# A change to a kernel

A Trainium2 kernel in raw Bass. Each change is traced through the code before it is run; then its result is given, and at the end why.

## The inputs

From the reference program:

~~~python
kernel_name = 'mk_adj_preln_d1_adj_r2_1bc152'
_drawn_inputs = setup_inputs
def setup_inputs(seed: int=0):
    np.random.seed(seed)
    _w = jnp.asarray
    def _rec_inputs():
        import jax
        import jax.numpy as jnp
        _gk = jax.random.key(seed)
        x = -0.0002928 + 1 * jax.random.normal(jax.random.fold_in(_gk, 1), (4096, 256), jnp.float32)
        _w = (1.0 + jnp.arange(4096, dtype=jnp.float32)) ** (-0.5)
        _w = _w / _w.mean()
        _pij = jnp.clip(0.00195312 * _w[:, None] * _w[None, :], 0.0, 1.0)
        _a = jax.random.uniform(jax.random.fold_in(_gk, 2), (4096, 4096)) < _pij
        _a = jnp.logical_or(_a, jnp.swapaxes(_a, -1, -2))
        _a = jnp.logical_or(_a, jnp.eye(4096, dtype=bool))
        _af = _a.astype(jnp.float32)
        _af = _af * jax.random.uniform(jax.random.fold_in(_gk, 3), (4096, 4096), jnp.float32, 0.05, 5.41998)
        adj = _af
        return (x, adj)
    x, adj = _rec_inputs()
    def _L0_gnn_setup():
        import jax, jax.numpy as jnp
        import numpy as np
        N = 4096
        D = 256
        key = jax.random.key(seed)
        ks = jax.random.split(key, 6)
        s = 1.0 / np.sqrt(D)
        return {'x': jax.random.normal(ks[0], (N, D), jnp.float32), 'spatial_encoding': jax.random.normal(ks[1], (N, N), jnp.float32), 'edge_encoding': jax.random.normal(ks[2], (N, N), jnp.float32), 'Wq': jax.random.normal(ks[3], (D, D), jnp.float32) * s, 'bq': jnp.zeros((D,), jnp.float32), 'Wk': jax.random.normal(ks[4], (D, D), jnp.float32) * s, 'bk': jnp.zeros((D,), jnp.float32), 'Wv': jax.random.normal(ks[5], (D, D), jnp.float32) * s, 'bv': jnp.zeros((D,), jnp.float32)}
    _L0_gnn_all = _L0_gnn_setup()
    _L0_gnn_in = {k: v for k, v in _L0_gnn_all.items() if k in ('Wq', 'bq', 'Wk', 'bk', 'Wv', 'bv')}
    del _L0_gnn_all
    return {'x': x, 'adj': adj, 'L0_gnn_Wq': _L0_gnn_in['Wq'], 'L0_gnn_bq': _L0_gnn_in['bq'], 'L0_gnn_Wk': _L0_gnn_in['Wk'], 'L0_gnn_bk': _L0_gnn_in['bk'], 'L0_gnn_Wv': _L0_gnn_in['Wv'], 'L0_gnn_bv': _L0_gnn_in['bv']}
def setup_inputs(seed=0):
    import zlib
    import numpy as np
    out = dict(_drawn_inputs(seed))
    spreads = {'L0_gnn_bq': (0.0, 0.71), 'L0_gnn_bk': (0.0, 0.8), 'L0_gnn_bv': (0.0, 0.1)}
    factors = {}
    for name, (base, spread) in spreads.items():
        noise = np.random.default_rng([zlib.crc32(name.encode()), seed]).standard_normal(out[name].shape)
        drawn = base * np.exp(spread * noise) if base else spread * noise
        out[name] = jnp.asarray(drawn.astype(out[name].dtype))
    for name, factor in factors.items():
        out[name] = (out[name] * factor).astype(out[name].dtype)
    return out
~~~

## The kernel

This version passes the check below. Lines that stand in the diff are not repeated here, as marked.

~~~python
import concourse.bass as bass
from concourse import mybir
from contextlib import ExitStack
def graph_attention_kernel(nc, x_groups, adj_units, w_pack, b_pack, bv, out):
    f32 = mybir.dt.float32
    f32r = mybir.dt.float32r
    ALU = mybir.AluOpType
    ACT = mybir.ActivationFunctionType
    AX = mybir.AxisListType
    P = 128
    D = 256
    DB = D // P
    GROUPS, _, GT, _ = x_groups.shape
    TILES = GROUPS * GT
    BLOCKS, UNITS = adj_units.shape[0], adj_units.shape[1]
    QB = adj_units.shape[4]
    QS = QB // P
# ... lines 18 to 24 stand in the diff
    EPS = 1e-5
    QSCALE = 0.5 * float(D) ** -0.5
    WB = 2 * DB * D + DB * D
    VW = D + 2
    ctx = ExitStack()
    with ctx:
        def sb(name, shape, dt=f32, within=ctx):
            return within.enter_context(nc.sbuf_tensor(name, shape, dt))
        def sem(name):
            return ctx.enter_context(nc.semaphore(name))
        hT = sb("hT", [P, 2, DB, TILES * P], f32r)
        v = sb("v", [P, TILES, D + VW], f32r)
        qhl = sb("qhl", [P, 2, 2, DB, QB], f32r)
        G = sb("G", [P, 2, DB, D], f32r)
        ident = sb("ident", [P, P])
        bv_rows = sb("bv_rows", [P, D])
        acc = sb("acc", [P, BANK])
        row_max = sb("row_max", [P, QS])
        row_shift = sb("row_shift", [P, QS])
        max_rows = sb("max_rows", [P, QS, P])
        m_row = sb("m_row", [P, 2, QB])
        row_terms = sb("row_terms", [P, TILES])
        query_bias = sb("query_bias", [P, DB])
        term_bias = sb("term_bias", [P, 1])
        inv_sum = sb("inv_sum", [P, QS])
        ring_a = sb("ring_a", [P, FIRST, BANK])
# ... lines 51 to 65 stand in the diff
        p_hi = sb("p_hi", [P, PB, KT, QB], f32r)
        p_lo = sb("p_lo", [P, PB, KT, QB], f32r)
        x_res = sb("x_res", [P, QS, D])
        ps = ctx.enter_context(nc.psum_tensor("ps", [P, 8, BANK], f32))
        S_BANK, E_BANK, O_BANK, A_BANK, X_BANK = 0, 2, 4, 6, 7
        HT_BANK, V_BANKS = 2, (4, 6)
        wqk_nat = w_all[:, 0:2 * DB * D].rearrange("p (w o i) -> p w o i", w=2, o=DB)
        wv_nat = w_all[:, 2 * DB * D:WB].rearrange("p (i o) -> p i o", i=DB)
        bq_col = bias_cols[:, 0:DB]
        bk_pair = bias_cols[:, DB:3 * DB].rearrange("p (k n) -> p k n", k=DB)
        def slot(s):
            n = s % RING
# ... lines 78 to 91 stand in the diff
        s_zero = sem("ident_zeroed")
        s_ident = sem("ident_made")
        s_const = sem("constants_made")
        s_nhi = sem("wq_wk_hi_written")
        s_nlo = sem("wq_wk_lo_written")
        s_whi = sem("wv_hi_written")
        s_wlo = sem("wv_lo_written")
        s_bb = sem("bias_products_ready")
        s_g = sem("G_done")
        s_ghi = sem("G_hi_written")
        s_glo = sem("G_lo_written")
        s_bmm = sem("bias_terms_done")
        s_uhi = sem("wq_bk_hi_written")
        s_ulo = sem("wq_bk_lo_written")
        s_stat = sem("bn_stats_done")
# ... lines 107 to 113 stand in the diff
        s_vmm = sem("v_projected")
        s_vhi = sem("v_hi_written")
        s_vlo = sem("v_lo_written")
        s_qmm = sem("q_projected")
        s_qhi = sem("q_hi_written")
        s_qlo = sem("q_lo_written")
# ... lines 120 to 125 stand in the diff
        s_rows = sem("row_max_spread")
        s_bcast = sem("row_max_broadcast")
        s_m = sem("row_max_in_rows")
        s_sub = sem("max_subtracted")
        s_exp = sem("exp_written")
        s_phi = sem("p_hi_written")
        s_plo = sem("p_lo_written")
        s_pv = sem("pv_done")
        s_inv = sem("inv_sum_ready")
        s_xb = sem("x_res_biased")
        s_fin = sem("result_ready")
        block = ctx.enter_context(nc.Block())
        @block.sync
        def _(sp):
            def load_adj(s):
                if s >= RING:
                    sp.wait_ge(s_exp, s - RING + 1)
# ... lines 143 to 151 stand in the diff
                sp.dma_start(x_res[:, :, :], x_groups[b * QS // GT, :, b * QS % GT:b * QS % GT + QS])\
                    .then_inc(s_xr, 16)
# ... lines 154 to 166 stand in the diff
                load_adj(s)
            for g in range(2, GROUPS):
                load_x(g)
                load_adj(2 * g - 2)
# ... lines 171 to 180 stand in the diff
                    load_adj(s)
                b, u = (s - RING) // UNITS, (s - RING) % UNITS
                if b >= 1 and u == 2:
                    store(b - 1)
                if u == 4:
                    if b == 0:
                        sp.wait_ge(s_vmm, TILES // 2)
                    load_x_res(b)
            store(BLOCKS - 1)
            sp.wait_ge(s_out, 16 * BLOCKS)
        @block.gpsimd
        def _(pool):
            nc.gpsimd.memset(ident[:, :], 0.0).then_inc(s_zero, 1)
            pool.wait_ge(s_zero, 1)
            nc.gpsimd.affine_select(out=ident[:, :], in_=ident[:, :], compare_op=ALU.not_equal, fill=1.0,
                                    base=0, pattern=[[-1, P]], channel_multiplier=1).then_inc(s_ident, 1)
            nc.gpsimd.memset(minus_half[:, :], -0.5)
            nc.gpsimd.memset(ones[:, :], 1.0)
            nc.gpsimd.memset(v[:, :, D:VW].bitcast(f32), 1.0).then_inc(s_const, 1)
# ... lines 200 to 220 stand in the diff
                if u == 0:
                    pool.wait_ge(s_m, b + 1)
                m = m_row[:, b % 2].rearrange("p (one q) -> p one q", one=1).broadcast_to([P, KT, QB])
                nc.gpsimd.tensor_tensor(slot_tiles(w), slot_tiles(w), m, ALU.subtract).then_inc(s_sub, 1)
                if u == UNITS - 4:
                    pool.wait_ge(s_xr, 16 * (b + 1))
                    at = bv_rows[:, :].rearrange("p (one d) -> p one d", one=1).broadcast_to([P, QS, D])
                    nc.gpsimd.tensor_tensor(x_res[:, :, :], x_res[:, :, :], at, ALU.add).then_inc(s_xb, 1)
# ... lines 229 to 242 stand in the diff
                for ib in range(DB):
                    for a, c in ((0, 0), (0, 1), (1, 0)):
                        last = nc.tensor.matmul(dst, lhs(a, ib), rhs(c, ib), start=(n == 0), stop=(n == 3 * DB - 1))
                        n += 1
                return last
            def multiply_weights():
                pe.wait_ge(s_nlo, 2)
                for m in range(DB):
                    last = split_product(ps[:, V_BANKS[1], m * D:(m + 1) * D],
                                         lambda a, ob: wqk[:, 0, a, ob, m * P:(m + 1) * P],
# ... lines 253 to 258 stand in the diff
                                         bk_pair[:, ob, :], start=(ob == 0), stop=(ob == DB - 1))
                for m in range(DB):
                    for ob in range(DB):
                        nc.tensor.matmul(ps[:, V_BANKS[0], 2 * DB + m:2 * DB + m + 1],
                                         wqk_nat[:, 1, ob, m * P:(m + 1) * P],
                                         bq_col[:, ob:ob + 1], start=(ob == 0), stop=(ob == DB - 1))
                for ob in range(DB):
                    last = nc.tensor.matmul(ps[:, V_BANKS[0], 3 * DB:3 * DB + 1], ones[:, :],
                                            bias_products[:, ob:ob + 1], start=(ob == 0), stop=(ob == DB - 1))
                last.then_inc(s_bmm, 1)
            def project_q(b):
                if b == 1:
                    pe.wait_ge(s_qlo, 1)
                if b >= 2:
                    pe.wait_ge(s_red, b - 1)
                for ob in range(DB):
                    last = split_product(ps[:, X_BANK, ob * QB:(ob + 1) * QB],
                                         lambda a, ib: G[:, a, ib, ob * P:(ob + 1) * P],
                                         lambda a, ib: hT[:, a, ib, b * QB:(b + 1) * QB])
# ... lines 278 to 284 stand in the diff
                                         lambda a, ib: hT[:, a, ib, t * P:(t + 1) * P],
                                         lambda c, ib: wv_T[:, c, ib, :])
                last.then_inc(s_vmm, 1)
            def scores(s):
                b, u = s // UNITS, s % UNITS
                if u == 0:
                    pe.wait_ge(s_qlo, b + 1)
                if s >= 2:
                    pe.wait_ge(s_add, s - 1)
                for k in range(KT):
                    at = (KT * u + k) * P
                    last = split_product(ps[:, S_BANK + s % 2, k * QB:(k + 1) * QB],
                                         lambda a, ib: hT[:, a, ib, at:at + P],
# ... lines 298 to 310 stand in the diff
                for i in range(QS):
                    last = nc.tensor.transpose(ps[:, X_BANK, i * P:(i + 1) * P], max_rows[:, i, :], ident[:, :])
                last.then_inc(s_bcast, 1)
            def weigh_values(w):
                b, u = w // UNITS, w % UNITS
                if u == 0 and b > 0:
                    pe.wait_ge(s_fin, b)
                pe.wait_ge(s_plo, w + 1)
                for k in range(KT):
                    n = KT * u + k
                    for i in range(QS):
                        hi = p_hi[:, w % PB, k, i * P:(i + 1) * P]
                        lo = p_lo[:, w % PB, k, i * P:(i + 1) * P]
                        nc.tensor.matmul(ps[:, O_BANK + i, 0:VW], hi, v[:, n, 0:VW], start=(n == 0), stop=False)
                        nc.tensor.matmul(ps[:, O_BANK + i, 0:D], hi, v[:, n, VW:VW + D], start=False, stop=False)
                        last = nc.tensor.matmul(ps[:, O_BANK + i, 0:VW], lo, v[:, n, 0:VW], start=False,
                                                stop=(n == TILES - 1))
                last.then_inc(s_pv, 1)
# ... lines 329 to 351 stand in the diff
                if u == 0 and b <= BLOCKS:
                    turn_max(b - 1)
                if u == 1 and b <= BLOCKS:
# ... lines 355 to 372 stand in the diff
                    act.wait_ge(s_score, UNITS * (b - 1))
                for ob in range(DB):
                    nc.scalar.activation(qhl[:, b % 2, 0, ob, :], ps[:, X_BANK, ob * QB:(ob + 1) * QB], ACT.Identity,
# ... lines 376 to 383 stand in the diff
            act.wait_ge(s_wv, 16)
# ... lines 385 to 390 stand in the diff
            nc.scalar.mul(term_bias[:, :], ps[:, V_BANKS[0], 3 * DB:3 * DB + 1], QSCALE).then_inc(s_uhi, 1)
# ... lines 392 to 402 stand in the diff
                if w >= 2:
                    act.wait_ge(s_plo, w - 1)
                nc.scalar.activation(ps[:, E_BANK + w % 2, :], slot(w), ACT.Exp, scale=2.0).then_inc(s_exp, 1)
            def write_p_hi(w):
                act.wait_ge(s_exp, w + 1)
                if w >= PB:
                    act.wait_ge(s_pv, w - PB + 1)
                nc.scalar.copy(p_hi[:, w % PB], bank_tiles(E_BANK + w % 2)).then_inc(s_phi, 1)
# ... lines 411 to 445 stand in the diff
                    last = nc.vector.scalar_tensor_tensor(qhl[:, b % 2, 1, ob, :],
                                                          ps[:, X_BANK, ob * QB:(ob + 1) * QB],
# ... lines 448 to 458 stand in the diff
                nc.vector.tensor_tensor(slot(s), ps[:, S_BANK + s % 2, :], slot(s), ALU.add).then_inc(s_add, 1)
            def running_max(s):
                b, u = s // UNITS, s % UNITS
# ... lines 462 to 478 stand in the diff
                nc.vector.tensor_tensor(row_shift[:, :], row_max[:, :], term, ALU.add).then_inc(s_shift, 1)
                dve.wait_ge(s_shift, b + 1)
                wide = [a.rearrange("p (i one) -> p i one", one=1).broadcast_to([P, QS, P])
                        for a in (row_shift[:, :], term)]
                nc.vector.tensor_tensor(max_rows[:, :, :], wide[0], wide[1], ALU.subtract).then_inc(s_rows, 1)
            def write_p_lo(w):
                dve.wait_ge(s_phi, w + 1)
                nc.vector.tensor_tensor(p_lo[:, w % PB], bank_tiles(E_BANK + w % 2), p_hi[:, w % PB].bitcast(f32),
                                        ALU.subtract).then_inc(s_plo, 1)
            def finish(b):
                dve.wait_ge(s_pv, UNITS * (b + 1))
                nc.vector.reciprocal(inv_sum[:, :], ps[:, O_BANK:O_BANK + QS, D]).then_inc(s_inv, 1)
                dve.wait_ge(s_inv, b + 1)
                dve.wait_ge(s_xb, b + 1)
                for i in range(QS):
# ... lines 494 to 548 stand in the diff
                    q_lo(b + 1)
def kernel(**inputs):
    import numpy as np
    import concourse.bacc as bacc
    from concourse.bass_utils import run_bass_kernel_spmd
    P, QB, KT, GT = 128, 256, 2, 4
    x = np.asarray(inputs["x"])
    adj = np.asarray(inputs["adj"])
    n, d = x.shape
    wq, wk, wv = (np.asarray(inputs[f"L0_gnn_W{c}"]) for c in "qkv")
    bq, bk, bv = (np.asarray(inputs[f"L0_gnn_b{c}"]) for c in "qkv")
    def halves(a):
        return a.reshape(d // P, P, -1).transpose(1, 0, 2).reshape(P, -1)
    pad = np.zeros((P, d // P, 2), np.float32)
    pad[:, :, 0] = bk.reshape(d // P, P).T
    arrays = {
        "in_x": np.ascontiguousarray(x.reshape(-1, GT, P, d).transpose(0, 2, 1, 3)),
        "in_adj": np.ascontiguousarray(
            adj.reshape(n // QB, QB, n // (KT * P), KT, P).transpose(0, 2, 4, 3, 1)),
        "in_w": np.ascontiguousarray(np.concatenate(
            [halves(wq), halves(wk), halves(wv.T)], axis=1)),
        "in_b": np.ascontiguousarray(np.concatenate([bq.reshape(d // P, P).T, pad.reshape(P, -1)], axis=1)),
        "in_bv": np.ascontiguousarray(bv),
    }
    nc = bacc.Bacc("TRN2", target_bir_lowering=False, num_devices=1)
    args = [nc.dram_tensor(k, a.shape, mybir.dt.from_np(a.dtype), kind="ExternalInput").ap()
            for k, a in arrays.items()]
    out = nc.dram_tensor("out", [n // QB, P, QB // P, d], mybir.dt.float32, kind="ExternalOutput").ap()
    graph_attention_kernel(nc, *args, out)
    result = run_bass_kernel_spmd(nc, [arrays], core_ids=[0])
    return result.results[0]["out"].transpose(0, 2, 1, 3).reshape(n, d)
~~~

## The check

Each version is built for the chip and then run in the instruction-level simulator with its race detector on. The run must end, and the outputs must be finite and agree with the reference within bounds. A version can fail by a data race, a semaphore race, a deadlock, NaN or inf, wrong values, a read of memory that it has not written, or a refusal by the build. The simulator fills memory that was never written with NaN and refuses most reads of bytes that still belong to an earlier tile.

## Change 1, to the kernel above

~~~diff
--- before.py
+++ after.py
@@ -18,7 +18,10 @@
     KT = adj_units.shape[3]
     BANK = KT * QB
     STEPS = BLOCKS * UNITS
-    LAG = UNITS + 4
+    LAG = UNITS + 6
+    HOLD = (STEPS - 5,)
+    WARM = 14
+    XB = 3
     RING = 23
     PB = 3
     FIRST = UNITS
@@ -51,15 +54,21 @@
         with ExitStack() as early:
             wqk = sb("wqk", [P, 2, 2, DB, D], f32r, early)
             w_all = sb("w_all", [P, WB], f32, early)
+        with ExitStack() as later:
+            x_third = sb("x_third", [P, GT, D], f32, later)
+            sb("between", [P, 3, BANK], f32, later)
+            v_full = sb("v_full", [P, 2, 2, D], f32, later)
         ring_b = sb("ring_b", [P, RING - FIRST, BANK])
         with ExitStack() as prelude:
-            x_rows = sb("x_rows", [P, 2, GT, D], f32, prelude)
+            x_pair = sb("x_pair", [P, 2, GT, D], f32, prelude)
             wv_T = sb("wv_T", [P, 2, DB, VW], f32r, prelude)
             stats = sb("stats", [P, GT, 6], f32, prelude)
-            mean_var = sb("mean_var", [P, 2, GT, 2], f32, prelude)
+            mean_var = sb("mean_var", [P, XB, GT, 2], f32, prelude)
             var_eps = sb("var_eps", [P, GT], f32, prelude)
+            minus_mean = sb("minus_mean", [P, GT], f32, prelude)
             minus_half = sb("minus_half", [P, GT], f32, prelude)
-            rstd = sb("rstd", [P, 2, GT], f32, prelude)
+            rstd = sb("rstd", [P, XB, GT], f32, prelude)
+            offset = sb("offset", [P, XB, GT], f32, prelude)
             bias_cols = sb("bias_cols", [P, 3 * DB], f32, prelude)
             ones = sb("ones", [P, P], f32, prelude)
             bias_products = sb("bias_products", [P, DB], f32, prelude)
@@ -78,14 +87,18 @@
             return ring_a[:, n, :] if n < FIRST else ring_b[:, n - FIRST, :]
         def slot_tiles(s):
             return slot(s).rearrange("p (k q) -> p k q", k=KT)
+        def rows(g):
+            return x_third[:, :, :] if g % XB == 2 else x_pair[:, g % XB]
+        def due(s):
+            return None if s in HOLD else s - LAG - sum(h < s for h in HOLD)
         def bank_tiles(n):
             return ps[:, n, :].rearrange("p (k q) -> p k q", k=KT)
-        s_wqk = sem("wq_wk_loaded")
+        s_w = [sem(f"w{c}_loaded") for c in "qk"]
         s_wv = sem("wv_biases_loaded")
         s_bv = sem("bv_loaded")
         s_bc = sem("bias_columns_loaded")
         s_x0 = [sem(f"x_tile_loaded{j}") for j in range(GT)]
-        s_x = [sem(f"x_rows_loaded{b}") for b in range(2)]
+        s_x = [sem(f"x_rows_loaded{b}") for b in range(XB)]
         s_adj = [sem(f"adj_loaded{n}") for n in range(RING)]
         s_xr = sem("x_res_loaded")
         s_out = sem("out_stored")
@@ -107,7 +120,10 @@
         s_mv = sem("mean_var_ready")
         s_ve = sem("var_eps_ready")
         s_rstd = sem("rstd_ready")
+        s_off = sem("offset_ready")
         s_norm = sem("x_normalized")
+        s_norm2 = sem("x_tiles_2_3_normalized")
+        s_vfull = sem("v_copied")
         s_ht = sem("h_transposed")
         s_hhi = sem("h_hi_written")
         s_hlo = sem("h_lo_written")
@@ -120,6 +136,7 @@
         s_score = sem("scores_done")
         s_add = sem("logits_written")
         s_acc = sem("running_max_written")
+        s_cols = sem("key_halves_joined")
         s_turn = sem("max_turned")
         s_red = sem("row_max_reduced")
         s_shift = sem("row_max_shifted")
@@ -143,9 +160,11 @@
                 sp.dma_start(slot(s), adj_units[s // UNITS, s % UNITS].rearrange("p k q -> p (k q)"))\
                     .then_inc(s_adj[s % RING], 16)
             def load_x(g):
-                if g >= 2:
-                    sp.wait_ge(s_ht, DB * (g - 2) + DB)
-                sp.dma_start(x_rows[:, g % 2], x_groups[g]).then_inc(s_x[g % 2], 16)
+                if g == 2:
+                    sp.wait_ge(s_g, 1)
+                if g >= XB:
+                    sp.wait_ge(s_ht, DB * (g - XB + 1))
+                sp.dma_start(rows(g), x_groups[g]).then_inc(s_x[g % XB], 16)
             def load_x_res(b):
                 if b > 0:
                     sp.wait_ge(s_out, 16 * b)
@@ -154,13 +173,9 @@
             def store(b):
                 sp.wait_ge(s_fin, b + 1)
                 sp.dma_start(out[b], x_res[:, :, :]).then_inc(s_out, 16)
-            for j in range(2):
-                sp.dma_start(x_rows[:, 0, j], x_groups[0, :, j]).then_inc(s_x0[j], 16)
-            sp.dma_start(w_all[:, 0:2 * DB * D], w_pack[:, 0:2 * DB * D]).then_inc(s_wqk, 16)
-            for j in range(2, GT):
-                sp.dma_start(x_rows[:, 0, j], x_groups[0, :, j]).then_inc(s_x0[j], 16)
+            for j in range(GT):
+                sp.dma_start(rows(0)[:, j], x_groups[0, :, j]).then_inc(s_x0[j], 16)
             sp.dma_start(w_all[:, 2 * DB * D:], w_pack[:, 2 * DB * D:WB]).then_inc(s_wv, 16)
-            sp.dma_start(bias_cols[:, :], b_pack).then_inc(s_bc, 16)
             load_x(1)
             sp.dma_start(bv_rows[:, :], bass.AP(bv.tensor, 0, [[0, P], [1, D]])).then_inc(s_bv, 16)
             for s in range(2):
@@ -171,10 +186,13 @@
                 load_adj(2 * g - 1)
             for s in range(2 * GROUPS - 2, FIRST):
                 load_adj(s)
-            sp.wait_ge(s_ulo, 1)
             sp.wait_ge(s_glo, 1)
             sp.wait_ge(s_bmm, 1)
-            for s in range(FIRST, RING):
+            sp.wait_ge(s_ht, DB * (GROUPS - 2))
+            for s in range(FIRST, RING - 2):
+                load_adj(s)
+            sp.wait_ge(s_vlo, 2 * GROUPS)
+            for s in range(RING - 2, RING):
                 load_adj(s)
             for s in range(RING, STEPS + UNITS):
                 if s < STEPS:
@@ -200,21 +218,30 @@
             pool.wait_ge(s_const, 1)
             def make_rstd(g):
                 pool.wait_ge(s_mv, g + 1)
-                nc.gpsimd.tensor_scalar(var_eps[:, :], mean_var[:, g % 2, :, 1], EPS, 1.0, ALU.add, ALU.mult)\
+                nc.gpsimd.tensor_scalar(var_eps[:, :], mean_var[:, g % XB, :, 1], EPS, 1.0, ALU.add, ALU.mult)\
                     .then_inc(s_ve, 1)
-                pool.wait_ge(s_ve, g + 1)
-                nc.gpsimd.tensor_tensor(rstd[:, g % 2], var_eps[:, :], minus_half[:, :], ALU.pow).then_inc(s_rstd, 1)
-            def normalize(g):
+                if g > 0:
+                    pool.wait_ge(s_off, g)
+                nc.gpsimd.tensor_scalar(minus_mean[:, :], mean_var[:, g % XB, :, 0], -1.0, 0.0, ALU.mult, ALU.add)\
+                    .then_inc(s_ve, 1)
+                pool.wait_ge(s_ve, 2 * g + 2)
+                nc.gpsimd.tensor_tensor(rstd[:, g % XB], var_eps[:, :], minus_half[:, :], ALU.pow).then_inc(s_rstd, 1)
                 pool.wait_ge(s_rstd, g + 1)
-                for j in range(GT):
-                    last = nc.gpsimd.tensor_scalar(x_rows[:, g % 2, j], x_rows[:, g % 2, j],
-                                                   mean_var[:, g % 2, j, 0:1], rstd[:, g % 2, j:j + 1],
-                                                   ALU.subtract, ALU.mult)
-                last.then_inc(s_norm, 1)
+                nc.gpsimd.tensor_tensor(offset[:, g % XB], minus_mean[:, :], rstd[:, g % XB], ALU.mult)\
+                    .then_inc(s_off, 1)
+            def v_lo(g, pair):
+                pool.wait_ge(s_vhi, 2 * g + pair + 1)
+                t = GT * g + 2 * pair
+                nc.gpsimd.tensor_tensor(v[:, t:t + 2, VW:VW + D], v_full[:, pair], v[:, t:t + 2, 0:D].bitcast(f32),
+                                        ALU.subtract).then_inc(s_vlo, 1)
             make_rstd(0)
-            for g in range(1, GROUPS):
-                make_rstd(g)
-                normalize(g)
+            make_rstd(1)
+            make_rstd(2)
+            for g in range(GROUPS):
+                v_lo(g, 0)
+                v_lo(g, 1)
+                if g + XB < GROUPS:
+                    make_rstd(g + XB)
             pool.wait_ge(s_bv, 16)
             for w in range(STEPS):
                 b, u = w // UNITS, w % UNITS
@@ -229,14 +256,18 @@
         @block.tensor
         def _(pe):
             pe.wait_ge(s_ident, 1)
+            for _ in range(WARM):
+                nc.tensor.transpose(ps[:, X_BANK, 0:P], ident[:, :], ident[:, :])
             def transpose_h(g):
                 pe.wait_ge(s_norm, g + 1)
+                if g == 0:
+                    pe.wait_ge(s_norm2, 1)
                 for ib in range(DB):
                     if g > 0:
-                        pe.wait_ge(s_hlo, DB * (g - 1) + ib + 1)
+                        pe.wait_ge(s_hlo, g)
                     for j in range(GT):
                         last = nc.tensor.transpose(ps[:, HT_BANK + ib, j * P:(j + 1) * P],
-                                                   x_rows[:, g % 2, j, ib * P:(ib + 1) * P], ident[:, :])
+                                                   rows(g)[:, j, ib * P:(ib + 1) * P], ident[:, :])
                     last.then_inc(s_ht, 1)
             def split_product(dst, lhs, rhs):
                 n = 0
@@ -253,6 +284,7 @@
                                          lambda a, ob: wqk[:, 1, a, ob, :])
                 last.then_inc(s_g, 1)
                 pe.wait_ge(s_bb, 1)
+                pe.wait_ge(s_const, 1)
                 for m in range(DB):
                     for ob in range(DB):
                         nc.tensor.matmul(ps[:, V_BANKS[0], 2 * m:2 * m + 2], wqk_nat[:, 0, ob, m * P:(m + 1) * P],
@@ -278,7 +310,7 @@
                 last.then_inc(s_qmm, 1)
             def project_v(g, pair):
                 if g > 0:
-                    pe.wait_ge(s_vlo, 2 * (g - 1) + pair + 1)
+                    pe.wait_ge(s_vhi, 2 * (g - 1) + pair + 1)
                 for n in range(2):
                     t = GT * g + 2 * pair + n
                     last = split_product(ps[:, V_BANKS[pair] + n, 0:VW],
@@ -298,13 +330,12 @@
                                          lambda c, ib: qhl[:, b % 2, c, ib, :])
                 last.then_inc(s_score, 1)
             def turn_max(b):
-                pe.wait_ge(s_acc, b + 1)
+                pe.wait_ge(s_cols, b + 1)
                 if b + 1 < BLOCKS:
                     pe.wait_ge(s_qlo, b + 2)
                 for i in range(QS):
-                    for k in range(KT):
-                        last = nc.tensor.transpose(ps[:, X_BANK, (i * KT + k) * P:(i * KT + k + 1) * P],
-                                                   acc[:, k * QB + i * P:k * QB + (i + 1) * P], ident[:, :])
+                    last = nc.tensor.transpose(ps[:, X_BANK, i * P:(i + 1) * P], max_rows[:, i, :],
+                                               ident[:, :])
                 last.then_inc(s_turn, 1)
             def spread_max(b):
                 pe.wait_ge(s_rows, b + 1)
@@ -329,23 +360,26 @@
             multiply_weights()
             transpose_h(0)
             pe.wait_ge(s_glo, 1)
-            pe.wait_ge(s_hlo, DB)
+            pe.wait_ge(s_hlo, 1)
             project_q(0)
+            pe.wait_ge(s_ulo, 1)
+            project_v(0, 0)
             project_q(1)
-            pe.wait_ge(s_ulo, 1)
-            for g in range(GROUPS):
+            transpose_h(1)
+            scores(0)
+            pe.wait_ge(s_qlo, 2)
+            project_v(0, 1)
+            scores(1)
+            for g in range(1, GROUPS):
                 if g + 1 < GROUPS:
                     transpose_h(g + 1)
-                if g > 0:
-                    pe.wait_ge(s_hlo, DB * g + DB)
+                pe.wait_ge(s_hlo, g + 1)
                 project_v(g, 0)
                 scores(2 * g)
-                if g == 0:
-                    pe.wait_ge(s_qlo, 2)
                 project_v(g, 1)
                 scores(2 * g + 1)
             pe.wait_ge(s_vlo, 2 * GROUPS)
-            for s in range(FIRST, STEPS + LAG):
+            for s in range(FIRST, STEPS + LAG + len(HOLD)):
                 b, u = s // UNITS, s % UNITS
                 if s < STEPS:
                     scores(s)
@@ -355,18 +389,33 @@
                     spread_max(b - 1)
                 if u == UNITS // 2 and b + 1 < BLOCKS:
                     project_q(b + 1)
-                if s >= LAG:
-                    weigh_values(s - LAG)
+                if s not in HOLD and due(s) >= 0:
+                    weigh_values(due(s))
         @block.scalar
         def _(act):
-            act.wait_ge(s_wqk, 16)
             for w in range(2):
+                nc.scalar.dma_start(w_all[:, w * DB * D:(w + 1) * DB * D], w_pack[:, w * DB * D:(w + 1) * DB * D])\
+                    .then_inc(s_w[w], 16)
+            nc.scalar.dma_start(bias_cols[:, :], b_pack).then_inc(s_bc, 16)
+            for w in range(2):
+                act.wait_ge(s_w[w], 16)
                 nc.scalar.copy(wqk[:, w, 0], wqk_nat[:, w]).then_inc(s_nhi, 1)
             def h_hi(g):
-                for ib in range(DB):
-                    act.wait_ge(s_ht, DB * g + ib + 1)
-                    nc.scalar.activation(hT[:, 0, ib, g * GT * P:(g + 1) * GT * P], ps[:, HT_BANK + ib, :],
-                                         ACT.Relu).then_inc(s_hhi, 1)
+                if g == 0:
+                    for ib in range(DB):
+                        act.wait_ge(s_ht, ib + 1)
+                        last = nc.scalar.activation(hT[:, 0, ib, 0:GT * P], ps[:, HT_BANK + ib, :], ACT.Relu)
+                else:
+                    act.wait_ge(s_ht, DB * g + DB)
+                    last = nc.scalar.activation(hT[:, 0, :, g * GT * P:(g + 1) * GT * P],
+                                                ps[:, HT_BANK:HT_BANK + DB, :], ACT.Relu)
+                last.then_inc(s_hhi, 1)
+            def normalize(g, tiles):
+                act.wait_ge(s_off, g + 1)
+                for j in tiles:
+                    last = nc.scalar.activation(rows(g)[:, j], rows(g)[:, j], ACT.Identity,
+                                                bias=offset[:, g % XB, j:j + 1], scale=rstd[:, g % XB, j:j + 1])
+                return last
             def q_hi(b):
                 act.wait_ge(s_qmm, b + 1)
                 if b >= 2:
@@ -376,8 +425,11 @@
                                          bias=query_bias[:, ob:ob + 1]).then_inc(s_qhi, 1)
             def v_hi(g, pair):
                 act.wait_ge(s_vmm, 2 * g + pair + 1)
+                if g > 0:
+                    act.wait_ge(s_vlo, 2 * (g - 1) + pair + 1)
                 t = GT * g + 2 * pair
                 at = ps[:, V_BANKS[pair]:V_BANKS[pair] + 2, :]
+                nc.scalar.copy(v_full[:, pair], at[:, :, 0:D])
                 nc.scalar.copy(v[:, t:t + 2, 0:D], at[:, :, 0:D])
                 nc.scalar.activation(row_terms[:, t:t + 2], at[:, :, D], ACT.Identity, bias=term_bias[:, :],
                                      scale=QSCALE).then_inc(s_vhi, 1)
@@ -385,6 +437,7 @@
             nc.scalar.copy(wv_T[:, 0, :, 0:D], wv_nat).then_inc(s_whi, 1)
             act.wait_ge(s_g, 1)
             nc.scalar.mul(G[:, 0], ps[:, V_BANKS[1], :].rearrange("p (i o) -> p i o", i=DB), QSCALE).then_inc(s_ghi, 1)
+            normalize(0, range(GT // 2, GT)).then_inc(s_norm2, 1)
             act.wait_ge(s_bmm, 1)
             nc.scalar.copy(wv_T[:, 0, :, D:VW], ps[:, V_BANKS[0], 0:2 * DB].rearrange("p (i n) -> p i n", n=2))
             nc.scalar.mul(query_bias[:, :], ps[:, V_BANKS[0], 2 * DB:3 * DB], QSCALE)
@@ -392,11 +445,18 @@
             h_hi(0)
             act.wait_ge(s_uhi, 1)
             q_hi(0)
+            act.wait_ge(s_wlo, 1)
+            v_hi(0, 0)
             q_hi(1)
-            for g in range(GROUPS):
+            h_hi(1)
+            v_hi(0, 1)
+            normalize(2, range(GT)).then_inc(s_norm, 1)
+            for g in range(1, GROUPS):
                 if g + 1 < GROUPS:
                     h_hi(g + 1)
                 v_hi(g, 0)
+                if g + 2 < GROUPS:
+                    normalize(g + 2, range(GT)).then_inc(s_norm, 1)
                 v_hi(g, 1)
             def exponential(w):
                 act.wait_ge(s_sub, w + 1)
@@ -411,35 +471,41 @@
             def keep_max(b):
                 act.wait_ge(s_bcast, b + 1)
                 nc.scalar.copy(m_row[:, b % 2], ps[:, X_BANK, 0:QB]).then_inc(s_m, 1)
-            for s in range(FIRST, STEPS + LAG):
+            for s in range(FIRST, STEPS + LAG + len(HOLD)):
                 b, u = s // UNITS, s % UNITS
-                if LAG - 1 <= s < STEPS + LAG - 1:
-                    write_p_hi(s - LAG + 1)
+                if s not in HOLD and 0 <= due(s) + 1 < STEPS:
+                    write_p_hi(due(s) + 1)
                 if u == 1 and b <= BLOCKS:
                     keep_max(b - 1)
-                if LAG - 2 <= s < STEPS + LAG - 2:
-                    exponential(s - LAG + 2)
+                if s not in HOLD and 0 <= due(s) + 2 < STEPS:
+                    exponential(due(s) + 2)
                 if u == UNITS // 2 and b + 1 < BLOCKS:
                     q_hi(b + 1)
         @block.vector
         def _(dve):
+            def tile_stats(g, j):
+                if g == 0:
+                    dve.wait_ge(s_x0[j], 16)
+                elif j == 0:
+                    dve.wait_ge(s_mv, g)
+                    dve.wait_ge(s_x[g % XB], 16 * (g // XB + (1 if g % XB else 0)))
+                nc.vector.bn_stats(stats[:, j], rows(g)[:, j]).then_inc(s_stat, 1)
             def group_stats(g):
-                for j in range(GT):
-                    if g == 0:
-                        dve.wait_ge(s_x0[j], 16)
-                    elif j == 0:
-                        dve.wait_ge(s_x[g % 2], 16 * ((g + 1) // 2) if g % 2 else 16 * (g // 2))
-                    nc.vector.bn_stats(stats[:, j], x_rows[:, g % 2, j]).then_inc(s_stat, 1)
                 dve.wait_ge(s_stat, GT * g + GT)
                 for j in range(GT):
-                    last = nc.vector.bn_aggr(mean_var[:, g % 2, j], stats[:, j])
+                    last = nc.vector.bn_aggr(mean_var[:, g % XB, j], stats[:, j])
                 last.then_inc(s_mv, 1)
+            def normalize(g, tiles):
+                dve.wait_ge(s_rstd, g + 1)
+                for j in tiles:
+                    last = nc.vector.tensor_scalar(rows(g)[:, j], rows(g)[:, j], mean_var[:, g % XB, j, 0:1],
+                                                   rstd[:, g % XB, j:j + 1], ALU.subtract, ALU.mult)
+                last.then_inc(s_norm, 1)
             def h_lo(g):
-                for ib in range(DB):
-                    dve.wait_ge(s_hhi, DB * g + ib + 1)
-                    hi, lo = (hT[:, a, ib, g * GT * P:(g + 1) * GT * P] for a in range(2))
-                    nc.vector.scalar_tensor_tensor(lo, ps[:, HT_BANK + ib, :], 0.0, hi.bitcast(f32), ALU.max,
-                                                   ALU.subtract).then_inc(s_hlo, 1)
+                dve.wait_ge(s_hhi, g + 1)
+                hi, lo = (hT[:, a, :, g * GT * P:(g + 1) * GT * P] for a in range(2))
+                nc.vector.scalar_tensor_tensor(lo, ps[:, HT_BANK:HT_BANK + DB, :], 0.0, hi.bitcast(f32), ALU.max,
+                                               ALU.subtract).then_inc(s_hlo, 1)
             def q_lo(b):
                 dve.wait_ge(s_qhi, DB * b + DB)
                 for ob in range(DB):
@@ -448,11 +514,6 @@
                                                           query_bias[:, ob:ob + 1], qhl[:, b % 2, 0, ob, :].bitcast(f32),
                                                           ALU.add, ALU.subtract)
                 last.then_inc(s_qlo, 1)
-            def v_lo(g, pair):
-                dve.wait_ge(s_vhi, 2 * g + pair + 1)
-                t = GT * g + 2 * pair
-                nc.vector.tensor_tensor(v[:, t:t + 2, VW:VW + D], ps[:, V_BANKS[pair]:V_BANKS[pair] + 2, 0:D],
-                                        v[:, t:t + 2, 0:D].bitcast(f32), ALU.subtract).then_inc(s_vlo, 1)
             def add_adj(s):
                 dve.wait_ge(s_score, s + 1)
                 dve.wait_ge(s_adj[s % RING], 16 * (s // RING + 1))
@@ -462,17 +523,21 @@
                 if u == 0:
                     return
                 dve.wait_ge(s_add, s + 1)
-                if u == UNITS - 1 and b > 0:
-                    dve.wait_ge(s_turn, b)
                 kept = acc[:, :] if b == 0 else ps[:, A_BANK, :]
                 first = slot(s - 1) if u == 1 else kept
                 to = acc[:, :] if u == UNITS - 1 else kept
                 last = nc.vector.tensor_tensor(to, first, slot(s), ALU.max)
                 if u == UNITS - 1:
                     last.then_inc(s_acc, 1)
+                    dve.wait_ge(s_acc, b + 1)
+                    if b > 0:
+                        dve.wait_ge(s_bcast, b)
+                    halves = acc[:, :].rearrange("p (k i n) -> p k i n", k=KT, i=QS)
+                    nc.vector.tensor_tensor(max_rows[:, :, :], halves[:, 0], halves[:, 1], ALU.max)\
+                        .then_inc(s_cols, 1)
             def reduce_max(b):
                 dve.wait_ge(s_turn, b + 1)
-                nc.vector.tensor_reduce(out=row_max[:, :], in_=ps[:, X_BANK, :].rearrange("p (i k) -> p i k", i=QS),
+                nc.vector.tensor_reduce(out=row_max[:, :], in_=ps[:, X_BANK, 0:QB].rearrange("p (i k) -> p i k", i=QS),
                                         axis=AX.X, op=ALU.max).then_inc(s_red, 1)
                 term = row_terms[:, QS * b:QS * b + QS]
                 dve.wait_ge(s_red, b + 1)
@@ -494,55 +559,65 @@
                     last = nc.vector.scalar_tensor_tensor(x_res[:, i], ps[:, O_BANK + i, 0:D], inv_sum[:, i:i + 1],
                                                           x_res[:, i], ALU.mult, ALU.add)
                 last.then_inc(s_fin, 1)
-            group_stats(0)
+            for j in range(GT // 2):
+                tile_stats(0, j)
             for w in range(2):
                 dve.wait_ge(s_nhi, w + 1)
                 nc.vector.tensor_tensor(wqk[:, w, 1], wqk_nat[:, w], wqk[:, w, 0].bitcast(f32),
                                         ALU.subtract).then_inc(s_nlo, 1)
-            dve.wait_ge(s_rstd, 1)
-            for j in range(GT):
-                last = nc.vector.tensor_scalar(x_rows[:, 0, j], x_rows[:, 0, j], mean_var[:, 0, j, 0:1],
-                                               rstd[:, 0, j:j + 1], ALU.subtract, ALU.mult)
-            last.then_inc(s_norm, 1)
+            for j in range(GT // 2, GT):
+                tile_stats(0, j)
+            group_stats(0)
             dve.wait_ge(s_bc, 16)
             nc.vector.tensor_tensor(bias_products[:, :], bq_col, bk_pair[:, :, 0], ALU.mult).then_inc(s_bb, 1)
             dve.wait_ge(s_whi, 1)
             nc.vector.tensor_tensor(wv_T[:, 1, :, 0:D], wv_nat, wv_T[:, 0, :, 0:D].bitcast(f32),
                                     ALU.subtract).then_inc(s_wlo, 1)
-            group_stats(1)
             dve.wait_ge(s_ghi, 1)
             nc.vector.scalar_tensor_tensor(G[:, 1], ps[:, V_BANKS[1], :].rearrange("p (i o) -> p i o", i=DB), QSCALE,
                                            G[:, 0].bitcast(f32), ALU.mult, ALU.subtract).then_inc(s_glo, 1)
+            normalize(0, range(GT // 2))
+            for j in range(GT):
+                tile_stats(1, j)
+            group_stats(1)
             h_lo(0)
             dve.wait_ge(s_uhi, 1)
             nc.vector.tensor_tensor(wv_T[:, 1, :, D:VW], ps[:, V_BANKS[0], 0:2 * DB].rearrange("p (i n) -> p i n", n=2),
                                     wv_T[:, 0, :, D:VW].bitcast(f32), ALU.subtract).then_inc(s_ulo, 1)
+            normalize(1, range(GT))
             q_lo(0)
+            for j in range(GT):
+                tile_stats(2, j)
+            group_stats(2)
             q_lo(1)
-            for g in range(GROUPS):
+            h_lo(1)
+            for j in range(GT):
+                tile_stats(3, j)
+            add_adj(0)
+            group_stats(3)
+            for g in range(1, GROUPS):
                 if g + 1 < GROUPS:
                     h_lo(g + 1)
-                if g > 0:
-                    add_adj(2 * g - 1)
-                if g + 2 < GROUPS:
-                    group_stats(g + 2)
-                v_lo(g, 0)
-                if g > 0:
-                    running_max(2 * g - 1)
+                add_adj(2 * g - 1)
+                if g + XB < GROUPS:
+                    for j in range(GT):
+                        tile_stats(g + XB, j)
+                running_max(2 * g - 1)
+                if g + XB < GROUPS:
+                    group_stats(g + XB)
                 add_adj(2 * g)
-                v_lo(g, 1)
                 running_max(2 * g)
             add_adj(FIRST - 1)
-            for s in range(FIRST, STEPS + LAG + 1):
+            for s in range(FIRST, STEPS + LAG + len(HOLD) + 1):
                 b, u = s // UNITS, s % UNITS
-                if s - LAG >= UNITS and (s - LAG) % UNITS == 0:
-                    finish((s - LAG) // UNITS - 1)
+                if s not in HOLD and due(s) > 0 and due(s) % UNITS == 0:
+                    finish(due(s) // UNITS - 1)
                 if s - 1 < STEPS:
                     running_max(s - 1)
                 if u == 1 and b <= BLOCKS:
                     reduce_max(b - 1)
-                if LAG - 1 <= s < STEPS + LAG - 1:
-                    write_p_lo(s - LAG + 1)
+                if s not in HOLD and 0 <= due(s) + 1 < STEPS:
+                    write_p_lo(due(s) + 1)
                 if s < STEPS:
                     add_adj(s)
                 if u == UNITS // 2 and b + 1 < BLOCKS:
~~~

### Trace

1. Hunks, in order.
- Constants: `LAG` = 22, `HOLD` = (251,), `WARM`, `XB` = 3.
- SBUF: a `later` stack (`x_third`, `between`, `v_full`) over the `early` area; `x_pair`; three-deep `mean_var`/`rstd`/`offset`; `minus_mean`.
- Helpers `rows`, `due`; semaphores `s_w`, `s_off`, `s_norm2`, `s_cols`, `s_x[3]`.
- SP: new waits in `load_x`, slots 16-20 and 21-22 loaded separately.
- Pool: `offset`, and `v_lo` moved here.
- PE: warm transposes, one `s_hlo` per group, `s_vhi` for bank reuse, `turn_max` on `max_rows`, new prelude order.
- ACT: weight DMAs, joined `h_hi`, `normalize`, `v_full` copy, `due`.
- DVE: `tile_stats`, joined `h_lo`, `max_rows` join, new order.

2. Geometry: UNITS = 16, BLOCKS = 16, STEPS = 256, GROUPS = 8, FIRST = 16. The early area has `wqk` at bytes 0-8192, wq at 8192-10240, wk at 10240-12288, wv at 12288-14336. The later stack gives `x_third` 0-4096, `between` 4096-10240, `v_full` 10240-14336. `ring_b` is 7 x 2048 = 14336, so slots 16-17 are `x_third`, 18-20 `between`, 21-22 `v_full`.

3. Space: the persistent large buffers are 65536+65792+8192+4096+512+1024+2048+1024+2048+32768 = 183040 bytes. `ring_b` 14336 and `p_hi`+`p_lo`+`x_res` 14336 make 211712. The small ones are 164 bytes, 288 with padding, so about 212000 against about 208 KiB. The prelude is about 13.3 KB, below 14336, so the peak does not grow.

4. Does `load_x(2)` overwrite live weights? It waits `s_g`, after the last matmul that reads `wqk`; the DVE and ACT uses precede `s_nlo`, which PE awaited. `v_hi(0,0)` writes over wk: PE's raw wk reads end at `s_bmm`, awaited on ACT. `v_hi(0,1)` covers wv, whose DVE reader ends at `s_wlo`, awaited before `v_hi(0, 0)`.

5. Slots 16-20 wait `s_ht` 12, so groups 0-5 are transposed, and `x_third` held only 2 and 5. `s_bmm` covers the wq bytes. Slots 21-22 wait `s_vlo` 16, the final read of `v_full`. Dropping SP's `s_ulo` wait leaves no reader uncovered: wv lies in slot 22 only.

6. x counts: group 3 waits `s_x[0]` for 16 (its first load there), group 4 waits `s_x[1]` for 32, group 6 `s_x[0]` for 32, group 7 `s_x[1]` for 48. `load_x(g)` waits `s_ht` 2(g-2), the end of group g-3, so no two loads of one semaphore are in flight. `stats` is guarded by `s_mv` g before each new group.

7. Pool's `make_rstd`: `minus_mean` is rewritten only after `s_off` g; `s_ve` 2g+2 needs both writers; `offset` waits `s_rstd`. `mean_var`, `rstd` and `offset` of slot g%3 are rewritten only after group g+3 has loaded, hence after group g was normalized and transposed. `-mean*rstd` as ACT bias with scale `rstd` equals the DVE form.

8. Is `s_norm` fed by two engines out of order? DVE gives 1 and 2. ACT's first increment, `normalize(2)`, follows `h_hi(1)`, which waits `s_ht` 4, and that needs `s_norm` 2. The counts are ordered; ACT gives 3-8. Group 0's ACT half has `s_norm2`.

9. Startup, traced for a cycle. PE: weights, `transpose_h(0)`, q0, v(0,0), q1, `transpose_h(1)`, scores(0), v(0,1), scores(1). ACT: G, half of group 0, `h_hi(0)`, q_hi(0), v_hi(0,0), q_hi(1), `h_hi(1)`, v_hi(0,1), `normalize(2)`. DVE: `h_lo(0)`, ulo, `normalize(1)`, q_lo(0), stats 2, q_lo(1), `h_lo(1)`, stats 3, add 0. `transpose_h(1)` needs `s_norm` 2, given before q_lo(0). Stats 3 need `s_ht` 2, already given. `normalize(3)` needs `make_rstd(3)`, behind `v_lo(0,1)`, which needs only v_hi(0,1). A middle trip g = 2: `transpose_h(3)` needs `s_norm` 4 from ACT's g = 1 trip. `make_rstd(4)` follows DVE's g = 1 statistics. No cycle. At g = 7 nothing further is loaded, and adds 13, 14, then 15 follow.

10. PSUM: the joined `h_hi` and `h_lo` use banks 2-3; PE waits `s_hlo` g, and DVE waits `s_hhi`, raised by the later of group 0's two activations. v banks 4-7 are now read only by ACT, so `s_vhi` suffices. Bank 7 is shared with q: `s_qlo` 2 precedes v(0,1). Bank 4 held bias terms, closed by `s_ulo` before v(0,0). The warm transposes use bank 7, unread before `project_q(0)`. The Trainium skill's PSUM page warns that two engines in one bank and quadrant collide; these waits keep them apart.

11. Pool's `v_lo` takes both inputs from SBUF, which matters because GpSimd cannot touch PSUM by the same page. `v_hi` waits `s_vlo` 2(g-1)+pair+1 before rewriting `v_full`; its `s_vhi` sits on the last of three instructions of ACT's strict FIFO.

12. DVE no longer waits `s_vhi`, yet `reduce_max` reads `row_terms`, and A_BANK 6 was a v bank. Who orders these? ACT -> `s_vhi` -> pool -> `s_vlo` 16 -> PE -> `s_score` 17 and `s_turn` -> DVE. Both close. The prelude's `ones` has its own new `s_const` wait on PE.

13. `max_rows`: the join waits `s_acc` for `acc` and `s_bcast` b for the previous spread. The second write in `reduce_max` follows `s_turn` b+1. `(k i n)` gives query i*128+n, so the reduction over `X_BANK, 0:QB` is the right maximum. `acc` now has only DVE readers and writers, and DVE's own waits on `s_add` and `s_acc` order them, so dropping the `s_turn` wait is sound.

14. `due`: due(22) = 0, due(250) = 228, 251 none, due(252) = 229, due(278) = 255. p_hi/p_lo start at s = 21, exp at 20, without gap or repeat at 251. DVE runs to s = 279, due 256, `finish(15)`.

15. Ring with the longer lag: add_adj(s) needs exp(s-23), at ACT step s-3, or s-2 past the hold; that needs p_lo(s-25), at DVE step s-4 or s-3. `store(b-1)` stands at SP s = 16b+25, while `finish(b-1)` is at 16b+22, or 16b+23 past the hold, and needs adjacency only to 16b+21. No cycle; the last block needs no more adjacency.

16. Bank 7 again: `project_q(2)` at s = 24 must follow ACT's `keep_max(0)` at step 17. Its visible wait is `s_red` 1 only. PE's weigh_values(0) at s = 22 waits `s_plo` 1, from p_hi(0) at ACT step 21, after `keep_max(0)`. Lag 22 still fits. For later b, the weigh at 16(b-1)+7 waits p_hi of ACT step 16(b-1)+6, past `keep_max` at +1.

17. `x_res` overlaps the tail of `wv_T` and the small prelude buffers; its load waits `s_vmm` 16, which follows `transpose_h(7)`, hence all normalizing, and all wv matmuls.

18. No fault was found. The riskiest new access is `v_full` over wk/wv and ring slots 21-22, closed by `act.wait_ge(s_wlo, 1)`, `act.wait_ge(s_bmm, 1)` and `sp.wait_ge(s_vlo, 2 * GROUPS)`. What stays open is whether the builder takes the Pool's f32r output. The forecast is a pass.

Verdict before the run: it passes the check (chance of passing: 87 in 100).

### Result

The version passed the check. It also gave the right result on a Trainium2 chip.

## Why change 1 passed

A near version failed with a data race:

~~~text
RaceCondition: Single-core race (core 0)
READ(ones) without proper synchronization with prior op WRITE(ones) which is Pool instruction #9, but this READ is only synchronized with Pool instructions through #7.
Prior Instruction I-637 :  PL Memset out=[dt.float32@ones_set:[[128, 128], [1, 128]]] mode=Const constant=1065353216 
Current Instruction I-1072 :  PE Matmult out=[dt.float32@ps_set+2054:[[4096, 128], [1, 1]]] in=[dt.float32@bias_products_set:[[2, 128], [1, 1]], dt.float32@ones_set:[[128, 128], [1, 128]]] start_tensor_calc=True stop_tensor_calc=False tile_size=(128, 128) tile_position=(0, 0) 
~~~

From that version to this one:

~~~diff
--- before.py
+++ after.py
@@ -221,4 +221,6 @@
                 nc.gpsimd.tensor_scalar(var_eps[:, :], mean_var[:, g % XB, :, 1], EPS, 1.0, ALU.add, ALU.mult)\
                     .then_inc(s_ve, 1)
+                if g > 0:
+                    pool.wait_ge(s_off, g)
                 nc.gpsimd.tensor_scalar(minus_mean[:, :], mean_var[:, g % XB, :, 0], -1.0, 0.0, ALU.mult, ALU.add)\
                     .then_inc(s_ve, 1)
@@ -283,4 +285,5 @@
                 last.then_inc(s_g, 1)
                 pe.wait_ge(s_bb, 1)
+                pe.wait_ge(s_const, 1)
                 for m in range(DB):
                     for ob in range(DB):
@@ -485,4 +488,5 @@
                     dve.wait_ge(s_x0[j], 16)
                 elif j == 0:
+                    dve.wait_ge(s_mv, g)
                     dve.wait_ge(s_x[g % XB], 16 * (g // XB + (1 if g % XB else 0)))
                 nc.vector.bn_stats(stats[:, j], rows(g)[:, j]).then_inc(s_stat, 1)
~~~

The race reported is on the constant `ones`. Pool fills it with a memset, and PE reads it in the last products of `multiply_weights`, with `bias_products`.

In the kernel before the change, DVE ran `dve.wait_ge(s_rstd, 1)` before it made `bias_products`. Pool issued that rstd work only after `pool.wait_ge(s_const, 1)`, so PE's `pe.wait_ge(s_bb, 1)` also carried the memset. The change moves DVE's normalization behind `bias_products`. After that, `s_bb` depends only on the bias columns and earlier DVE work, while `s_nlo` and `s_ident` say nothing of `ones`.

The added `pe.wait_ge(s_const, 1)` replaces the lost chain. `s_const` is raised by the memset of `v`, issued after that of `ones`. Both span all 128 partitions, so each Q7 core finishes its share of `ones` first.

The near version lacks this line. Its message names the pair: Pool instruction #9, the memset I-637, against PE matmul I-1072, ordered only through Pool #7. The rule, from the message and the code, is that a cross-engine read needs a wait that reaches its writer. The version with the line passed the check and gave the right result on the chip.

The trace in hindsight. The forecast was right. For the race reported, the deciding step is 12, in its last clause: `ones` "has its own new `s_const` wait on PE". It quotes neither the memset nor the old chain through `s_rstd` and `s_bb` whose loss makes the wait necessary, and step 18 ranks `v_full` as riskiest instead.

Recounted: 183040, 211712 and 164 bytes, the `s_x` values 16, 32, 32 and 48, `due(250)` = 228, `due(252)` = 229, `due(278)` = 255 and `finish(15)` at step 279 all agree.

Step 18 left open whether the build takes Pool's f32r output, a doubt about unseen builder behaviour; the pass settles it.

To carry over. When a reorder moves a wait on one engine past the increment that another engine relies on, list every buffer whose writer was covered only through that wait, constants set by an early memset included, and find a new wait for each.
